# A change to a kernel

A Trainium2 kernel in raw Bass. Each change is traced through the code before it is run; then its result is given, and at the end why.

## The inputs

The reference program's inputs, by name, type and shape:

~~~text
x: float32 [64, 64, 128]
ctx_1024: float32 [64, 64, 128]
L0_xattn_Wq: float32 [128, 128]
L0_xattn_bq: float32 [128]
L0_xattn_Wk: float32 [128, 128]
L0_xattn_bk: float32 [128]
L0_xattn_Wv: float32 [128, 128]
L0_xattn_bv: float32 [128]
L0_xattn_Wo: float32 [128, 128]
L0_xattn_bo: float32 [128]
L0_ffn_router_w: float32 [128, 16]
L0_ffn_gate_w: float32 [16, 128, 128]
L0_ffn_up_w: float32 [16, 128, 128]
L0_ffn_down_w: float32 [16, 128, 128]
L1_xattn_Wq: float32 [128, 1024]
L1_xattn_bq: float32 [1024]
L1_xattn_Wk: float32 [128, 1024]
L1_xattn_bk: float32 [1024]
L1_xattn_Wv: float32 [128, 1024]
L1_xattn_bv: float32 [1024]
L1_xattn_Wo: float32 [1024, 128]
L1_xattn_bo: float32 [128]
L1_ffn_w1: float32 [512, 128]
L1_ffn_w2: float32 [128, 512]
~~~

## The kernel

This version passes the check below. Parts that the changes do not touch are left out, as marked.

~~~python
from contextlib import ExitStack
import concourse.bass as bass
from concourse import mybir
F32 = mybir.dt.float32
BF16 = mybir.dt.bfloat16
I32 = mybir.dt.int32
U32 = mybir.dt.uint32
ALU = mybir.AluOpType
ACT = mybir.ActivationFunctionType
AX = mybir.AxisListType
P = 128
S = 64
D = 128
# ... lines 14 to 19 left out
FF = 512
EPS = 1e-5
MAGIC = 12582912.0
# ... lines 23 to 50 left out
def ge(eng, sem, value):
    if isinstance(value, int) and value <= 0:
        return
    eng.wait_ge(sem, value)
def alone(eng, passed):
    eng.sem_inc(passed, 1)
class Tiles:
    def __init__(self, total, reg, const, unroll):
        self.total, self.reg, self.const, self.unroll = total, reg, const, unroll
    def at(self, off):
        k = self.const + off
        return (k if self.reg is None else self.reg * self.unroll + k), k % self.unroll
    def lap(self, off):
        k = (self.const + off) // self.unroll
        return k if self.reg is None else self.reg + k
    def has(self, off):
        return self.reg is not None or 0 <= self.const + off < self.total
# ... lines 68 to 80 left out
class Steps:
    def __init__(self, eng, sem):
        self.eng, self.sem, self.before, self.k = eng, sem, 0, 0
    def turn(self, ts, total, kinds, grouped={}):
        u = ts.unroll
        if ts.reg is None:
            self.before = sum(c * max(0, min(total, ts.const + off)) for off, c in kinds.values())
            self.before += sum(c * (max(0, min(total, ts.const + off)) // u) for off, c in grouped.values())
        else:
            self.before = sum(c * (ts.const + off) for off, c in kinds.values()) + ts.reg * (u * sum(c for _, c in kinds.values()))
            if grouped:
                self.before = self.before + sum(c * ((ts.const + off) // u) for off, c in grouped.values()) + ts.reg * sum(c for _, c in grouped.values())
        self.k = 0
    def did(self, kind, ins):
        ins.then_inc(self.sem, 1)
        self.k += 1
        self.eng.wait_ge(self.sem, self.before + self.k)
# ... lines 98 to 107 left out
def mid(ap, t):
    if isinstance(t, int):
        return ap[:, t]
    return ap[:, bass.ds(t, 1)].squeeze(1)
# ... lines 112 to 115 left out
def phase1(nc, NT, x_in, ctx_dup, consts_in, w, keep, xbuf, ybuf, later):
    x_all, idx_all, w_all, counts = keep["x_all"], keep["idx_all"], keep["w_all"], keep["counts"]
    G = 4
    NG = NT // G
    with ExitStack() as ctx:
        def sb(name, shape, dt=F32):
            return ctx.enter_context(nc.sbuf_tensor(name, shape, dt))
        def sem(name):
            return ctx.enter_context(nc.semaphore(name))
        cst = keep["cst"]
        ident = cst[:, C_ID:C_ID + P]
        wq, wk, wv, wo = (sb(f"p1_{n}", [D, D]) for n in ("wq", "wk", "wv", "wo"))
        wr = sb("p1_wr", [D, E])
        bq, bk = sb("p1_bq", [P, 1]), sb("p1_bk", [P, 1])
        bqm = sb("p1_bqm", [P, 8])
        bv, bo = sb("p1_bv", [P, D]), sb("p1_bo", [P, D])
        tri, ones = sb("p1_tri", [P, P], BF16), sb("p1_ones", [P, P], BF16)
        cT = [sb(f"p1_cT{i}", [D, 2, 2, S]) for i in range(G)]
        stat, mv_all, rstd_all = sb("p1_st", [P, NT, 6]), sb("p1_mv", [P, NT, 2]), sb("p1_rs", [P, NT])
        stat2, mv2, rstd2 = sb("p1_st2", [P, 6]), sb("p1_mv2", [P, G, 2]), sb("p1_rs2", [P, G])
        xln = [sb(f"p1_xln{i}", [P, D]) for i in range(2)]
        xT = [sb(f"p1_xT{i}", [D, P]) for i in range(2)]
        kb = [sb(f"p1_kb{i}", [P, 2, 2, S]) for i in range(2)]
# ... lines 139 to 156 left out
        idx = [sb(f"p1_idx{i}", [P, 2], I32) for i in range(G)]
        ps_s = ctx.enter_context(nc.psum_tensor("ps_s", [P, 2, 4, 2, S], F32))
        ps_p = ctx.enter_context(nc.psum_tensor("ps_p", [P, 2, 4, P], F32))
        ps_x = ctx.enter_context(nc.psum_tensor("ps_x", [P, 4, P], F32))
# ... lines 161 to 167 left out
        mv_done, rs_done, xln_done, bo_done = sem("mv_done"), sem("rs_done"), sem("xln_done"), sem("bo_done")
        turned_x, xT_done = sem("turned_x"), sem("xT_done")
        qk_mm, k_done, qm_done = sem("qk_mm"), sem("k_done"), sem("qm_done")
        v_mm, vb_done = sem("v_mm"), sem("vb_done")
        s_mm, sub_done, exp_done = sem("s_mm"), sem("sub_done"), sem("exp_done")
# ... lines 173 to 180 left out
        passed = sem("passed")
# ... lines 182 to 186 left out
        def _(sp):
# ... lines 188 to 194 left out
            def turn(ts):
                if ts.reg is None and ts.const == 2:
                    for dst, src in later:
                        sp.dma_start(dst, src).then_inc(later_in, 16)
                if ts.has(3):
                    t, p = ts.at(3)
                    ge(sp, v_mm, t - G + 1)
                    sp.dma_start(cT[p][:, :, :, :], one(ctx_dup, t)).then_inc(c_ld[p], 16)
# ... lines 203 to 205 left out
        def _(pe):
# ... lines 207 to 209 left out
            def turn(ts):
# ... lines 211 to 293 left out
        def _(act):
# ... lines 295 to 298 left out
            def turn(ts):
# ... lines 300 to 304 left out
                if ts.has(-1):
                    t, p = ts.at(-1)
                    ge(act, o_mm, t - 1)
                    for r in range(2):
                        act.wait_ge(turned_p, 2 * t + 1 + r)
                        act.activation(pT[p % 2][:, r, :, :], ps_p[:, r, :, :], ACT.Copy).then_inc(pT_done, 1)
                if ts.has(0):
                    t, p = ts.at(0)
                    p %= 2
                    for r in range(2):
                        act.wait_ge(sub_done, 2 * t + 1 + r)
                        act.activation(pr[p][:, r, :, :, :], pr[p][:, r, :, :, :], ACT.Exp, scale=D0 ** -0.5).then_inc(exp_done, 1)
                if ts.has(2):
# ... lines 318 to 321 left out
                    for r in range(2):
                        rows = slice(64 * r, 64 * r + 64)
                        last = act.activation(kb[p][rows, :, r, :], ps_q[rows, 1, :].rearrange("p (b s) -> p b s", b=2), ACT.Identity, bias=bk[rows, :])
                    last.then_inc(k_done, 1)
                    for j in range(8):
                        last = act.activation(qm[p][:, :, j, :], ps_q[:, 0, :].rearrange("p (b s) -> p b s", b=2), ACT.Identity,
                                              bias=bqm[:, j:j + 1], scale=mask[:, j:j + 1])
                    last.then_inc(qm_done, 1)
                if ts.full(LOG):
                    act.wait_ge(top_done, ts.lap(LOG) + 1)
                    act.activation(ex[:, :, :], ex[:, :, :], ACT.Exp).then_inc(rexp_done, 1)
                if ts.has(3):
                    t, p = ts.at(3)
                    act.wait_ge(turned_x, t + 1)
                    ge(act, qk_mm, t - 1)
                    act.activation(xT[p % 2][:, :], ps_x[:, 0, :], ACT.Copy).then_inc(xT_done, 1)
            turns(act, NT, BACK, AHEAD, turn, G)
        @block.gpsimd
        def _(g):
# ... lines 341 to 350 left out
            g.tensor_scalar(rstd_all[:, :], mv_all[:, :, 1], EPS, None, ALU.add).then_inc(rs_step, 1)
            g.wait_ge(rs_step, 1)
            g.wait_ge(zero_st, 48)
            g.tensor_tensor(rstd_all[:, :], rstd_all[:, :], half.broadcast_to([P, NT]), ALU.pow).then_inc(rs_done, 1)
            def turn(ts):
                steps.turn(ts, NT, {"idx": (SCAT, 1)}, {"eps2": (-2, 1)})
                if ts.full(-2):
                    q = ts.lap(-2)
                    g.wait_ge(mv2_done, q * G + G)
                    ge(g, x2_done, q * G)
                    alone(g, passed)
                    steps.did("eps2", g.tensor_scalar(rstd2[:, :], mv2[:, :, 1], EPS, None, ALU.add))
                    g.tensor_tensor(rstd2[:, :], rstd2[:, :], half.broadcast_to([P, G]), ALU.pow).then_inc(rs2_done, 1)
                if ts.has(3):
                    t, p = ts.at(3)
                    g.wait_ge(xln_done, t + 1)
                    alone(g, passed)
                    g.tensor_tensor(mid(x_all, t), mid(x_all, t), bo[:, :], ALU.add).then_inc(bo_done, 1)
                if ts.has(SCAT):
                    t, p = ts.at(SCAT)
                    g.wait_ge(idx_done, ts.lap(SCAT) + 1)
                    g.wait_ge(kept, t + 1)
                    ge(g, sc[p], ts.lap(SCAT) * 32)
                    steps.did("idx", g.tensor_copy(idx[p][:, :], mid(idx_all, t)))
                    for k in range(2):
                        alone(g, passed)
                        g.indirect_dma_start(xbuf, bass.IndirectOffsetOnAxis(ap=idx[p][:, k:k + 1], axis=0), x2_kept[p][:, :], None,
                                             bounds_check=ZERO - 1, oob_is_err=False).then_inc(sc[p], 16)
                if ts.has(KEEP):
                    t, p = ts.at(KEEP)
                    g.wait_ge(x2_done, t + 1)
                    ge(g, sc[p], ts.lap(KEEP) * 32)
                    alone(g, passed)
                    g.tensor_copy(x2_kept[p][:, :], x2[p][:, :]).then_inc(kept, 1)
                if ts.has(0):
                    t, p = ts.at(0)
                    p %= 2
                    g.wait_ge(rc_done, t + 1)
                    probs = pr[p][:, :, :, :, :].rearrange("p b j r k -> p (b j r) k")
                    g.tensor_tensor(probs, probs,
                                    rc[p][:, :].unsqueeze(2).broadcast_to([P, 16, S]), ALU.mult).then_inc(pr_done, 1)
            turns(g, NT, BACK, AHEAD, turn, G)
            for p in range(G):
                g.wait_ge(sc[p], 32 * (NT // G))
        @block.vector
        def _(v):
# ... lines 397 to 413 left out
            v.tensor_scalar(bqm[:, :], mask, bq[:, :], None, ALU.mult).then_inc(setup, 1)
# ... lines 415 to 417 left out
            v.wait_ge(rs_done, 1)
# ... lines 419 to 423 left out
            def turn(ts):
                steps.turn(ts, NT, {"max": (0, 2), "od": (-1, 1), "sum": (0, 1), "st2": (-1, 1)}, {"top": (LOG, 3), "rank": (RANK, 8)})
                if ts.has(0):
# ... lines 427 to 429 left out
                    for r in range(2):
                        v.wait_ge(s_mm, 2 * t + 1 + r)
# ... lines 432 to 434 left out
                        v.tensor_tensor(pr[p][:, r, :, :, :].rearrange("p j h k -> p (j h) k"), scores, m.unsqueeze(2).broadcast_to([P, 8, S]),
                                        ALU.subtract).then_inc(sub_done, 1)
                if ts.has(-1):
# ... lines 438 to 441 left out
                    v.scalar_tensor_tensor(oT[p % 2][:, :, :], ps_o[:, 0:2, 0:S], even, od[:, :, :], ALU.mult, ALU.add).then_inc(oT_done, 1)
                if ts.has(X2):
                    t, p = ts.at(X2)
                    v.wait_ge(rs2_done, ts.lap(X2) + 1)
                    ge(v, turned_x2, t - G + 1)
                    ge(v, kept, t - G + 1)
                    v.tensor_scalar(x2[p][:, :], mid(x_all, t), mv2[:, p, 0:1], rstd2[:, p:p + 1], ALU.subtract, ALU.mult).then_inc(x2_done, 1)
                if ts.has(0):
                    t, p = ts.at(0)
                    v.wait_ge(exp_done, 2 * t + 2)
                    ge(v, pr_done, t - 1)
                    steps.did("sum", v.reduce_sum(sm[p % 2][:, :], pr[p % 2][:, :, :, :, :].rearrange("p b j r k -> p (b j r) k"), AX.X))
                    v.reciprocal(rc[p % 2][:, :], sm[p % 2][:, :]).then_inc(rc_done, 1)
                if ts.full(LOG):
# ... lines 456 to 463 left out
                    v.tensor_tensor(ex[:, :, :], lg[:, :, :], lg[:, :, 16:17].broadcast_to([P, G, 24]), ALU.subtract).then_inc(top_done, 1)
# ... lines 465 to 469 left out
                    v.tensor_tensor(oh[:, :, :, :], iota.unsqueeze(1).unsqueeze(1).broadcast_to([P, G, 2, E]),
                                    idf[:, :, :].unsqueeze(3).broadcast_to([P, G, 2, E]), ALU.is_equal).then_inc(oh_done, 1)
                if ts.full(RANK):
# ... lines 473 to 479 left out
                    v.tensor_tensor(carry[:, :, :], ps_v[:, CT:CT + 32].rearrange("p (k e) -> p k e", k=2), carry[:, :, :], ALU.add).then_inc(rk_done, 1)
# ... lines 481 to 490 left out
                    v.tensor_scalar(group(idx_all, g, G), pos[:, :, :], drop, None, ALU.add).then_inc(idx_done, 1)
                if ts.has(1):
                    t, p = ts.at(1)
                    v.wait_ge(v_mm, t + 1)
                    ge(v, o_mm, t - 1)
                    for r in range(2):
                        rows = slice(64 * r, 64 * r + 64)
                        ins = v.tensor_tensor(
# ... lines 499 to 502 left out
                    ins.then_inc(vb_done, 1)
                if ts.has(4):
                    t, p = ts.at(4)
                    ge(v, turned_x, t - 1)
                    v.tensor_scalar(xln[p % 2][:, :], mid(x_all, t), mid(mv_all, t)[:, 0:1], mid1(rstd_all, t), ALU.subtract, ALU.mult).then_inc(xln_done, 1)
                if ts.has(-1):
                    t, p = ts.at(-1)
                    v.wait_ge(ao_mm, t + 1)
                    v.wait_ge(bo_done, t + 1)
                    v.tensor_tensor(mid(x_all, t), ps_o[:, 2, :], mid(x_all, t), ALU.add).then_inc(x1_done, 1)
# ... lines 513 to 520 left out
def phase2(nc, NT, keep, xbuf, ybuf):
# ... lines 522 to 527 left out
    with ExitStack() as ctx:
        def sb(name, shape, dt=F32):
            return ctx.enter_context(nc.sbuf_tensor(name, shape, dt))
        def sem(name):
            return ctx.enter_context(nc.semaphore(name))
# ... lines 533 to 537 left out
        past, taken, at = sb("p2_past", [P, E]), sb("p2_taken", [P, 3, E]), sb("p2_at", [P, 4])
# ... lines 539 to 545 left out
        xT = [sb(f"p2_xT{i}", [D, P]) for i in range(4)]
# ... lines 547 to 550 left out
        ps_x, ps_g, ps_h, ps_y = ([ctx.enter_context(nc.psum_tensor(f"p2_{n}{i}", [P, 512], F32)) for i in range(2)]
# ... lines 552 to 555 left out
        x_mm, xT_done, g_mm, sg_done, h_done, h_mm, hT_done, y_mm, y_done = (
            sem(n) for n in ("x_mm", "xT2_done", "g_mm", "sg_done", "h_done", "h_mm", "hT_done", "y_mm", "y_done"))
        v_step = sem("v_step2")
        passed = sem("passed")
        block = ctx.enter_context(nc.Block())
        LOAD, TX, HID, TH, DOWN, OUT = 5, 2, -1, -2, -4, -5
        BACK, AHEAD = 6, 5
        row_known, word_known = {}, {}
        def rows(ts):
# ... lines 565 to 583 left out
        def _(sp):
            sp.wait_ge(tabled, 1)
            def turn(ts):
                if ts.has(LOAD):
                    t, p = ts.at(LOAD)
                    ge(sp, x_mm, t - U + 1)
                    sp.dma_start(xe[p][:, :], xbuf[bass.ds(rows(ts), P), :]).then_inc(x_ld[p], 16)
            turns(sp, NS, BACK, AHEAD, turn, U)
        @block.gpsimd
        def _(g):
            def turn(ts):
                if ts.has(OUT):
                    t, p = ts.at(OUT)
                    g.wait_ge(y_done, t + 1)
                    g.dma_start(one(ybuf[0:NS * P, :].rearrange("(t p) d -> t p d", p=P), t), ye[p][:, :]).then_inc(y_st[p], 16)
# ... lines 599 to 602 left out
        def _(pe):
# ... lines 604 to 608 left out
            def turn(ts):
                if ts.has(0):
                    t, p = ts.at(0)
                    pe.wait_ge(xT_done, t + 1)
                    ge(pe, h_done, t - 1)
                    e = expert(ts, 0)
                    pe.matmul(ps_g[p % 2][:, 0:2 * P], xT[p % 4][:, :], gu[:, bass.ds(e * (2 * P), 2 * P)],
                              start=True, stop=True).then_inc(g_mm, 1)
                if ts.has(TX):
                    t, p = ts.at(TX)
                    pe.wait_ge(x_ld[p], (ts.lap(TX) + 1) * 16)
                    ge(pe, xT_done, t - 1)
                    pe.transpose(ps_x[p % 2][:, 0:P], xe[p][:, :], ident).then_inc(x_mm, 1)
                if ts.has(TH):
                    t, p = ts.at(TH)
                    pe.wait_ge(h_done, t + 1)
                    ge(pe, hT_done, t - 1)
                    pe.transpose(ps_h[p % 2][:, 0:P], hh[p % 4][:, :], ident).then_inc(h_mm, 1)
                if ts.has(DOWN):
                    t, p = ts.at(DOWN)
                    pe.wait_ge(hT_done, t + 1)
                    ge(pe, y_done, t - 1)
                    e = expert(ts, DOWN)
                    pe.matmul(ps_y[p % 2][:, 0:D], hT[p % 4][:, :], dn[:, bass.ds(e * D, D)], start=True, stop=True).then_inc(y_mm, 1)
            turns(pe, NS, BACK, AHEAD, turn, U)
        @block.scalar
        def _(act):
            def turn(ts):
                if ts.has(OUT):
                    t, p = ts.at(OUT)
                    act.wait_ge(y_mm, t + 1)
                    ge(act, y_st[p], ts.lap(OUT) * 16)
                    act.activation(ye[p][:, :], ps_y[p % 2][:, 0:D], ACT.Copy).then_inc(y_done, 1)
                if ts.has(0):
                    t, p = ts.at(0)
                    act.wait_ge(g_mm, t + 1)
                    ge(act, h_done, t - 1)
                    act.activation(sg[p % 2][:, :], ps_g[p % 2][:, 0:P], ACT.Silu).then_inc(sg_done, 1)
                if ts.has(TX):
                    t, p = ts.at(TX)
                    act.wait_ge(x_mm, t + 1)
                    ge(act, g_mm, t - 3)
                    act.activation(xT[p % 4][:, :], ps_x[p % 2][:, 0:P], ACT.Copy).then_inc(xT_done, 1)
            turns(act, NS, BACK, AHEAD, turn, U)
        @block.vector
        def _(v):
# ... lines 655 to 684 left out
            for k in reversed(range(PACK - 1)):
                ins = v.scalar_tensor_tensor(word[:, :] if k else table[0:1, 1, :], last, float(E), who[:, k:k + P], ALU.mult, ALU.add)
# ... lines 687 to 717 left out
            def turn(ts):
                if ts.has(HID):
                    t, p = ts.at(HID)
                    v.wait_ge(sg_done, t + 1)
                    ge(v, h_mm, t - 3)
                    v.tensor_tensor(hh[p % 4][:, :], ps_g[p % 2][:, P:2 * P], sg[p % 2][:, :], ALU.mult).then_inc(h_done, 1)
                if ts.has(TH - 1):
                    t, p = ts.at(TH - 1)
                    v.wait_ge(h_mm, t + 1)
                    ge(v, y_mm, t - 3)
                    v.tensor_copy(hT[p % 4][:, :], ps_h[p % 2][:, 0:P]).then_inc(hT_done, 1)
                if ts.reg is None and 0 <= ts.const < 7:
                    remap(ts.const)
            turns(v, NS, BACK, AHEAD, turn, U)
def phase3(nc, NT, ctxT_in, keep, ybuf, out):
    cst, x_all, idx_all, w_all = keep["cst"], keep["x_all"], keep["idx_all"], keep["w_all"]
    HP = H1 // 2
    FC = FF // P
    XI, HID, HI, RES = -2, -3, -4, -5
    BACK, AHEAD = 6, 4
    with ExitStack() as ctx:
        def sb(name, shape, dt=F32):
            return ctx.enter_context(nc.sbuf_tensor(name, shape, dt))
        def sem(name):
            return ctx.enter_context(nc.semaphore(name))
        ident = cst[:, C_ID:C_ID + P]
        wq, wk, wv, wo_raw, bq, bk, bv, bo = (keep[n] for n in ("wq", "wk", "wv", "wo", "bq", "bk", "bv", "bo"))
        wo = sb("p3_wo", [P, HP, D])
        cT = [sb(f"p3_cT{i}", [D, P]) for i in range(2)]
        idx = [sb(f"p3_idx{i}", [P, 2], I32) for i in range(2)]
        gy = [[sb(f"p3_gy{i}{k}", [P, D]) for k in range(2)] for i in range(2)]
        stat, mv, rstd = ([sb(f"p3_{n}{i}", [P, k]) for i in range(2)] for n, k in (("st", 6), ("mv", 2), ("rs", 1)))
        xln = [sb(f"p3_xln{i}", [P, D]) for i in range(2)]
        xT = [sb(f"p3_xT{i}", [D, P]) for i in range(2)]
        qT = [sb(f"p3_qT{i}", [P, HP, 2, S]) for i in range(2)]
        kb = [sb(f"p3_kb{i}", [P, HP, 2, 2, S]) for i in range(2)]
        vd = [sb(f"p3_vd{i}", [P, 2, HP, D1]) for i in range(2)]
# ... lines 755 to 765 left out
        stat4, mv4, rstd4, am, qs, ds, am2, qs2, ds2 = ([sb(f"p4_{n}{i}", [P, k]) for i in range(2)] for n, k in (
            ("st", 6), ("mv", 2), ("rs", 1), ("am", 1), ("qs", 1), ("ds", 1), ("am2", 1), ("qs2", 1), ("ds2", 1)))
        xln4, xf = sb("p4_xln", [P, D]), sb("p4_xf", [P, D])
        xi, xiT = ([sb(f"p4_{n}{i}", [P, D], BF16) for i in range(2)] for n in ("xi", "xiT"))
        hid, hf = [sb(f"p4_h{i}", [P, FF]) for i in range(2)], sb("p4_hf", [P, FF])
        hi, hiT = ([sb(f"p4_{n}{i}", [P, FC, P], BF16) for i in range(2)] for n in ("hi", "hiT"))
        y = [sb(f"p4_y{i}", [P, D]) for i in range(2)]
        ps_r = ctx.enter_context(nc.psum_tensor("p3_r", [P, 2, 512], F32))
        ps_s = ctx.enter_context(nc.psum_tensor("p3_s", [P, 2, HP, S], F32))
        ps_o = ctx.enter_context(nc.psum_tensor("p3_o", [P, 2, HP, S], F32))
        ps_x = ctx.enter_context(nc.psum_tensor("p3_x", [P, 512], F32))
        ps_w = ctx.enter_context(nc.psum_tensor("p3_w", [P, 512], F32))
        ps_xi = ps_x[:, P:P + P // 2].bitcast(BF16)
        ps_hi = ps_r[:, 1, 0:FF // 2].bitcast(BF16)
        setup = sem("setup3")
        c_ld = [sem(f"c3_ld{i}") for i in range(2)]
# ... lines 782 to 794 stand in the diff
        block = ctx.enter_context(nc.Block())
        def upto(t, more):
            return min(t + more, NT) if isinstance(t, int) else t + more
        @block.sync
        def _(sp):
            def turn(ts):
                if ts.has(2):
                    t, p = ts.at(2)
                    ge(sp, v_mm, 2 * t - 2)
                    sp.dma_start(cT[p][:, :], one(ctxT_in, t)).then_inc(c_ld[p], 16)
                if ts.has(RES):
                    t, p = ts.at(RES)
                    sp.wait_ge(y_done, t + 1)
                    sp.dma_start(one(out, t), y[p][:, :]).then_inc(st[p], 16)
            turns(sp, NT, BACK, AHEAD, turn)
            for p in range(2):
                sp.wait_ge(st[p], 16 * (NT // 2))
        @block.tensor
        def _(pe):
            pe.wait_ge(setup, 1)
# ... lines 815 to 836 stand in the diff
                    pe.wait_ge(xT_done, upto(t, 2 - HID))
                    pe.transpose(ps_xi, xi[p][:, :], idb[:, :]).then_inc(xi_mm, 1)
                if ts.has(RES):
                    t, p = ts.at(RES)
                    pe.wait_ge(hiT_done, t + 1)
                    pe.wait_ge(x3_done, upto(t, -1 - RES))
                    for c in range(FC):
                        last = pe.matmul(ps_w[:, P:2 * P], hiT[p][:, c, :], wi[1][:, P * c:P * c + P], start=(c == 0), stop=(c == FC - 1))
# ... lines 845 to 865 stand in the diff
                if ts.has(HID):
                    t, p = ts.at(HID)
                    if ts.reg is None:
                        pe.wait_ge(w_rounded, 1)
                    pe.wait_ge(xiT_done, t + 1)
                    pe.wait_ge(vd_done, 2 * upto(t, 2 - HID) - 1)
                    ge(pe, h_done, t)
                    pe.matmul(ps_r[:, 0, :], xiT[p][:, :], wi[0][:, :], start=True, stop=True).then_inc(h_mm, 1)
                if ts.has(2):
                    t, p = ts.at(2)
                    pe.wait_ge(xln_done, t + 1)
                    ge(pe, xiT_done, t - 2 + HID + 1)
                    ge(pe, xT_done, t)
                    pe.transpose(ps_x[:, 0:P], xln[p][:, :], ident).then_inc(turned_x, 1)
                if ts.has(-1):
                    t, p = ts.at(-1)
# ... lines 882 to 887 left out
                        last = pe.matmul(ps_w[:, 0:D], oT[p][:, c, :, :], wo[:, c, :], start=(c == 0), stop=(c == HP - 1))
                    last.then_inc(ao_mm, 1)
                if ts.has(HI):
                    t, p = ts.at(HI)
                    pe.wait_ge(hi_done, t + 1)
                    pe.wait_ge(vd_done, 2 * upto(t, 2 - HI))
                    ge(pe, hiT_done, t)
                    for c in range(FC):
                        last = pe.transpose(ps_hi[:, P * c:P * c + P], hi[p][:, c, :], idb[:, :])
                    last.then_inc(hi_mm, 1)
                if ts.reg is None and ts.const == 0:
                    pe.wait_ge(w_sized, 1)
                    pe.matmul(ps_w[:, 2 * P:2 * P + 2], ones, wsum[:, :], start=True, stop=True).then_inc(w_mm, 1)
            turns(pe, NT, BACK, AHEAD, turn)
        @block.scalar
# ... lines 903 to 923 stand in the diff
                    for h in range(2):
                        act.wait_ge(q_mm, 2 * t + 1 + h)
# ... lines 926 to 939 stand in the diff
                    ge(act, hi_done, t - 1)
                    act.activation(hid[p][:, :], ps_r[:, 0, :], ACT.Gelu, scale=ds[p][:, :]).then_inc(h_done, 1)
                if ts.has(2):
                    t, p = ts.at(2)
                    act.wait_ge(turned_x, t + 1)
                    ge(act, q_mm, 2 * t - 2)
                    act.activation(xT[p][:, :], ps_x[:, 0:P], ACT.Copy).then_inc(xT_done, 1)
                if ts.has(HI):
                    t, p = ts.at(HI)
                    act.wait_ge(hi_mm, t + 1)
                    ge(act, y_mm, t - 1)
                    act.activation(hiT[p][:, :, :], ps_hi, ACT.Copy).then_inc(hiT_done, 1)
            turns(act, NT, BACK, AHEAD, turn)
        @block.gpsimd
        def _(g):
            g.wait_ge(setup, 1)
# ... lines 956 to 962 stand in the diff
                    ge(g, xi_done, t - 1)
                    alone(g, passed)
                    steps.did("eps4", g.tensor_scalar(rstd4[p][:, :], mv4[p][:, 1:2], EPS, None, ALU.add))
                    g.tensor_tensor(rstd4[p][:, :], rstd4[p][:, :], half, ALU.pow).then_inc(rs4_done, 1)
                if ts.has(4):
                    t, p = ts.at(4)
                    ge(g, mixed, t - 1)
                    steps.did("idx", g.tensor_copy(idx[p][:, :], mid(idx_all, t)))
                    for k in range(2):
                        alone(g, passed)
                        g.indirect_dma_start(gy[p][k][:, :], None, ybuf, bass.IndirectOffsetOnAxis(ap=idx[p][:, k:k + 1], axis=0)
                                             ).then_inc(got[p], 16)
                if ts.has(3):
                    t, p = ts.at(3)
                    g.wait_ge(mv_done, t + 1)
                    ge(g, xln_done, t - 1)
# ... lines 979 to 984 stand in the diff
                    g.wait_ge(vd_done, 2 * t + 2)
                    ge(g, o_mm, 2 * t - 2)
# ... lines 987 to 992 stand in the diff
            for p in range(2):
                v.memset(kb[p][:, :, :, :, :], 0.0)
                v.memset(rc[p][:, :, :], 0.0)
            v.tensor_scalar(wo[:, :, :], wo_raw[:, :, :], D1 ** -0.5, None, ALU.mult).then_inc(setup, 1)
            steps = Steps(v, v_step)
            done = [0]
            def step(ins):
                ins.then_inc(w_step, 1)
                done[0] += 1
                v.wait_ge(w_step, done[0])
            def round_weights():
                v.tensor_copy(idb[:, :], ident)
                for i in range(2):
                    ins = v.tensor_reduce(wsum[:, i:i + 1], wf[i][:, :], AX.X, ALU.add, apply_absolute_value=True)
                ins.then_inc(w_sized, 1)
                v.wait_ge(w_mm, 1)
                step(v.tensor_scalar(ws[:, :], ps_w[:, 2 * P:2 * P + 2], 1.0 / (FF * D), EPS, ALU.mult, ALU.max))
                step(v.reciprocal(wrs[:, :], ws[:, :]))
                for i in range(2):
                    step(v.tensor_scalar(wr[:, :], wf[i][:, :], wrs[:, i:i + 1], MAGIC, ALU.mult, ALU.add))
                    step(v.tensor_scalar(wr[:, :], wr[:, :], -MAGIC, 1.0, ALU.add, ALU.min))
                    ins = v.tensor_scalar(wi[i][:, :], wr[:, :], -1.0, None, ALU.max)
                    if i == 0:
# ... lines 1016 to 1022 stand in the diff
                    for b in range(2):
                        v.wait_ge(s_mm, 2 * t + 1 + b)
# ... lines 1025 to 1035 stand in the diff
                    wt = mid(w_all, t)
                    steps.did("mix", v.scalar_tensor_tensor(mid(x_all, t), gy[p][0][:, :], wt[:, 0:1], mid(x_all, t), ALU.mult, ALU.add))
                    v.scalar_tensor_tensor(mid(x_all, t), gy[p][1][:, :], wt[:, 1:2], mid(x_all, t), ALU.mult, ALU.add).then_inc(mixed, 1)
                    v.wait_ge(mixed, t + 1)
                    alone(v, passed)
                    steps.did("mix", v.bn_stats(stat[p][:, :], mid(x_all, t)))
                    alone(v, passed)
                    v.bn_aggr(mv[p][:, :], stat[p][:, :]).then_inc(mv_done, 1)
                if ts.has(0):
                    t, p = ts.at(0)
                    ge(v, vb_done, t - 1)
                    v.wait_ge(exp_done, 2 * t + 2)
                    steps.did("sum", v.reduce_sum(sm[p][:, :, :], pr[p][:, :, :, :], AX.X))
                    for x in range(2):
# ... lines 1050 to 1062 stand in the diff
                    ge(v, y_done, t - 1)
# ... lines 1064 to 1073 stand in the diff
                    steps.did("xi", v.tensor_scalar(xln4[:, :], mid(x_all, t), mv4[p][:, 0:1], rstd4[p][:, :], ALU.subtract, ALU.mult))
                    steps.did("xi", v.tensor_reduce(am[p][:, :], xln4[:, :], AX.X, ALU.max, apply_absolute_value=True))
                    steps.did("xi", v.tensor_scalar(am[p][:, :], am[p][:, :], EPS, 1.0 / 127.0, ALU.max, ALU.mult))
                    ge(v, h_done, t - 1)
                    v.tensor_scalar(ds[p][:, :], am[p][:, :], ws[:, 0:1], None, ALU.mult)
                    steps.did("xi", v.reciprocal(qs[p][:, :], am[p][:, :]))
# ... lines 1080 to 1094 stand in the diff
                    steps.did("st4", v.bn_stats(stat4[p][:, :], mid(x_all, t)))
                    alone(v, passed)
                    v.bn_aggr(mv4[p][:, :], stat4[p][:, :]).then_inc(mv4_done, 1)
                if ts.reg is None and ts.const == 0:
                    round_weights()
            turns(v, NT, BACK, AHEAD, turn)
def program(nc, NT, a, out):
    xbuf = nc.dram_tensor("slots_in", [ZERO + P, D], F32).ap()
    ybuf = nc.dram_tensor("slots_out", [(slot_tiles(NT * P) + 1) * P, D], F32).ap()
    with ExitStack() as ctx:
        def sb(name, shape, dt=F32):
            return ctx.enter_context(nc.sbuf_tensor(name, shape, dt))
        keep = dict(x_all=sb("x_all", [P, NT, D]), idx_all=sb("idx_all", [P, NT, 2], I32), w_all=sb("w_all", [P, NT, 2]),
                    counts=sb("counts", [P, 2, E]), cst=sb("cst", [P, N_CONST]), gu=sb("gu", [D, E * 2 * P]), dn=sb("dn", [P, E * D]),
                    wq=sb("l1_wq", [D, H1 * D1]), wk=sb("l1_wk", [D, H1 * D1]), wv=sb("l1_wv", [D, H1 * D1]), wo=sb("l1_wo", [P, H1 // 2, D]),
                    bq=sb("l1_bq", [P, H1 // 2]), bk=sb("l1_bk", [P, H1 // 2]), bv=sb("l1_bv", [P, H1 * D1 // 2]), bo=sb("l1_bo", [P, D]))
# ... lines 1111 to 1119 left out
        HP = H1 // 2
# ... lines 1121 to 1158 left out
~~~

## The check

Each version is built for the chip and then run in the instruction-level simulator with its race detector on. The run must end, and the outputs must be finite and agree with the reference within bounds. A version can fail by a data race, a semaphore race, a deadlock, NaN or inf, wrong values, a read of memory that it has not written, or a refusal by the build. The simulator fills memory that was never written with NaN and refuses most reads of bytes that still belong to an earlier tile.

## Change 1, to the kernel above

~~~diff
--- before.py
+++ after.py
@@ -782,13 +782,13 @@
         idx_done = sem("idx3_done")
         got = [sem(f"got{i}") for i in range(2)]
         mixed, x2_done, mv_done, rs_done, xln_done = (sem(n) for n in ("mixed", "x2r_done", "mv3_done", "rs3_done", "xln3_done"))
-        turned_x, xT_done, q_mm, q_done, k_mm, k_done, v_mm, vd_done, vb_done = (
-            sem(n) for n in ("turned3_x", "xT3_done", "q3_mm", "q3_done", "k3_mm", "k3_done", "v3_mm", "vd_done", "vb3_done"))
+        turned_x, xT_done, q_mm, q_done, k_mm, k0_done, k1_done, v_mm, vd_done, vb_done = (
+            sem(n) for n in ("turned3_x", "xT3_done", "q3_mm", "q3_done", "k3_mm", "k30_done", "k31_done", "v3_mm", "vd_done", "vb3_done"))
         s_mm, sub_done, exp_done, rc_done, o_mm, oT_done, ao_mm, x3_done = (
             sem(n) for n in ("s3_mm", "sub3_done", "exp3_done", "rc3_done", "o3_mm", "oT3_done", "ao3_mm", "x3_done"))
         w_sized, w_mm, w_rounded = sem("w_sized"), sem("w4_mm"), sem("w_rounded")
-        mv4_done, rs4_done, xi_done, xi_mm, xiT_done, h_mm, h_done, hi_done, hi_mm, hiT_done, y_mm, y_done = (
-            sem(n) for n in ("mv4_done", "rs4_done", "xi_done", "xi_mm", "xiT_done", "h4_mm", "h4_done", "hi_done", "hi_mm", "hiT_done", "y4_mm", "y4_done"))
+        mv4_done, rs4_done, qs2_done, bo_done, xi_done, xi_mm, xiT_done, h_mm, h_done, hi_done, hi_mm, hiT_done, y_mm, y_done = (
+            sem(n) for n in ("mv4_done", "rs4_done", "qs2_done", "bo3_done", "xi_done", "xi_mm", "xiT_done", "h4_mm", "h4_done", "hi_done", "hi_mm", "hiT_done", "y4_mm", "y4_done"))
         st = [sem(f"out_st{i}") for i in range(2)]
         v_step, g_step, w_step = sem("v_step3"), sem("g_step3"), sem("w_step")
         passed = sem("passed")
@@ -815,22 +815,43 @@
             def turn(ts):
                 if ts.has(0):
                     t, p = ts.at(0)
-                    pe.wait_ge(k_done, 2 * t + 2)
+                    pe.wait_ge(k0_done, 2 * t + 2)
+                    pe.wait_ge(k1_done, 2 * t + 2)
                     pe.wait_ge(q_done, 2 * t + 2)
                     for b in range(2):
                         ge(pe, sub_done, 2 * t - 1 + b)
                         for c in range(HP):
                             last = pe.matmul(ps_s[:, b, c, :], kb[p][:, c, b, :, :], qT[p][:, c, b, :], start=True, stop=True)
                         last.then_inc(s_mm, 1)
-                if ts.has(-1):
-                    t, p = ts.at(-1)
-                    pe.wait_ge(vb_done, t + 1)
-                    pe.wait_ge(exp_done, 2 * t + 2)
-                    for b in range(2):
+                def head_outputs(b):
+                    if ts.has(-1):
+                        t, p = ts.at(-1)
+                        if b == 0:
+                            pe.wait_ge(vb_done, t + 1)
+                        pe.wait_ge(exp_done, 2 * t + 1 + b)
                         ge(pe, oT_done, 2 * t - 1 + b)
                         for c in range(HP):
                             last = pe.matmul(ps_o[:, b, c, :], vb[p][:, b, c, :, :], pr[p][:, b, c, :], start=True, stop=True)
                         last.then_inc(o_mm, 1)
+                if ts.has(1):
+                    t, p = ts.at(1)
+                    pe.wait_ge(xT_done, t + 1)
+                    for h in range(2):
+                        ge(pe, vd_done, 2 * t - 1 + h)
+                        ge(pe, (h_done, hiT_done)[h], t - 1 + (HID, HI)[h])
+                        for c in range(4):
+                            last = pe.matmul(ps_r[:, h, P * c:P * c + P], wq[:, P * (4 * h + c):P * (4 * h + c + 1)], xT[p][:, :], start=True, stop=True)
+                        last.then_inc(q_mm, 1)
+                head_outputs(0)
+                if ts.has(1):
+                    t, p = ts.at(1)
+                    pe.wait_ge(c_ld[p], (ts.lap(1) + 1) * 16)
+                    for h in range(2):
+                        pe.wait_ge(q_done, 2 * t + 1 + h)
+                        for c in range(4):
+                            last = pe.matmul(ps_r[:, h, P * c:P * c + P], wk[:, P * (4 * h + c):P * (4 * h + c + 1)], cT[p][:, :], start=True, stop=True)
+                        last.then_inc(k_mm, 1)
+                head_outputs(1)
                 if ts.has(HID):
                     t, p = ts.at(HID)
                     pe.wait_ge(xi_done, t + 1)
@@ -845,21 +866,9 @@
                     last.then_inc(y_mm, 1)
                 if ts.has(1):
                     t, p = ts.at(1)
-                    pe.wait_ge(xT_done, t + 1)
-                    pe.wait_ge(c_ld[p], (ts.lap(1) + 1) * 16)
-                    for h in range(2):
-                        ge(pe, vd_done, 2 * t - 1 + h)
-                        ge(pe, (h_done, hiT_done)[h], t - 1 + (HID, HI)[h])
-                        for c in range(4):
-                            last = pe.matmul(ps_r[:, h, P * c:P * c + P], wq[:, P * (4 * h + c):P * (4 * h + c + 1)], xT[p][:, :], start=True, stop=True)
-                        last.then_inc(q_mm, 1)
-                    for h in range(2):
-                        pe.wait_ge(q_done, 2 * t + 1 + h)
-                        for c in range(4):
-                            last = pe.matmul(ps_r[:, h, P * c:P * c + P], wk[:, P * (4 * h + c):P * (4 * h + c + 1)], cT[p][:, :], start=True, stop=True)
-                        last.then_inc(k_mm, 1)
                     for b in range(2):
-                        pe.wait_ge(k_done, 2 * t + 1 + b)
+                        pe.wait_ge(k0_done, 2 * t + 1 + b)
+                        pe.wait_ge(k1_done, 2 * t + 1 + b)
                         for x in range(2):
                             last = pe.matmul(ps_r[64 * x:64 * x + 64, b, :], cT[p][:, S * b:S * b + S], wv[:, 512 * x:512 * x + 512], start=True, stop=True)
                         last.then_inc(v_mm, 1)
@@ -903,21 +912,17 @@
         def _(act):
             act.wait_ge(setup, 1)
             def turn(ts):
-                for b in range(2):
-                    if ts.has(0):
-                        t, p = ts.at(0)
+                if ts.has(0):
+                    t, p = ts.at(0)
+                    for b in range(2):
                         act.wait_ge(sub_done, 2 * t + 1 + b)
                         act.activation(pr[p][:, b, :, :], pr[p][:, b, :, :], ACT.Exp).then_inc(exp_done, 1)
+                def head_outputs(b):
                     if ts.has(-1):
                         t, p = ts.at(-1)
                         act.wait_ge(o_mm, 2 * t + 1 + b)
                         ge(act, ao_mm, t - 1)
                         act.activation(oT[p][:, :, b, :], ps_o[:, b, :, :], ACT.Copy).then_inc(oT_done, 1)
-                if ts.has(HID):
-                    t, p = ts.at(HID)
-                    act.wait_ge(xi_mm, t + 1)
-                    ge(act, h_mm, t - 1)
-                    act.activation(xiT[p][:, :], ps_xi, ACT.Copy).then_inc(xiT_done, 1)
                 if ts.has(1):
                     t, p = ts.at(1)
                     ge(act, s_mm, 2 * t - 2)
@@ -926,14 +931,21 @@
                         for c in range(4):
                             last = act.activation(qT[p][:, 4 * h + c, :, :], ps_r[:, h, P * c:P * c + P], ACT.Identity, bias=bq[:, 4 * h + c:4 * h + c + 1])
                         last.then_inc(q_done, 1)
+                head_outputs(0)
+                if ts.has(1):
+                    t, p = ts.at(1)
                     for h in range(2):
                         act.wait_ge(k_mm, 2 * t + 1 + h)
                         for c in range(4):
-                            for x in range(2):
-                                rows = slice(64 * x, 64 * x + 64)
-                                last = act.activation(kb[p][rows, 4 * h + c, :, x, :], ps_r[rows, h, P * c:P * c + P].rearrange("p (b s) -> p b s", b=2), ACT.Identity,
-                                                      bias=bk[rows, 4 * h + c:4 * h + c + 1])
-                        last.then_inc(k_done, 1)
+                            last = act.activation(kb[p][0:64, 4 * h + c, :, 0, :], ps_r[0:64, h, P * c:P * c + P].rearrange("p (b s) -> p b s", b=2), ACT.Identity,
+                                                  bias=bk[0:64, 4 * h + c:4 * h + c + 1])
+                        last.then_inc(k0_done, 1)
+                head_outputs(1)
+                if ts.has(HID):
+                    t, p = ts.at(HID)
+                    act.wait_ge(xi_mm, t + 1)
+                    ge(act, h_mm, t - 1)
+                    act.activation(xiT[p][:, :], ps_xi, ACT.Copy).then_inc(xiT_done, 1)
                 if ts.has(HID):
                     t, p = ts.at(HID)
                     act.wait_ge(h_mm, t + 1)
@@ -956,7 +968,7 @@
             half = cst[:, C_HALF:C_HALF + 1]
             steps = Steps(g, g_step)
             def turn(ts):
-                steps.turn(ts, NT, {"eps4": (XI, 1), "eps": (3, 1), "idx": (4, 1)})
+                steps.turn(ts, NT, {"eps4": (XI, 1), "eps": (3, 1), "idx": (4, 1), "hi": (HI, 1)})
                 if ts.has(XI):
                     t, p = ts.at(XI)
                     g.wait_ge(mv4_done, t + 1)
@@ -979,6 +991,11 @@
                     alone(g, passed)
                     steps.did("eps", g.tensor_scalar(rstd[p][:, :], mv[p][:, 1:2], EPS, None, ALU.add))
                     g.tensor_tensor(rstd[p][:, :], rstd[p][:, :], half, ALU.pow).then_inc(rs_done, 1)
+                if ts.has(3):
+                    t, p = ts.at(3)
+                    g.wait_ge(xln_done, t + 1)
+                    alone(g, passed)
+                    g.tensor_tensor(mid(x_all, t), mid(x_all, t), bo[:, :], ALU.add).then_inc(bo_done, 1)
                 if ts.has(0):
                     t, p = ts.at(0)
                     g.wait_ge(rc_done, t + 1)
@@ -987,6 +1004,15 @@
                     g.tensor_tensor(vb[p][:, :, :, :, :].rearrange("p b c x d -> p (b c) x d"),
                                     vd[p][:, :, :, :].rearrange("p b c d -> p (b c) d").unsqueeze(2).broadcast_to([P, 2 * HP, 2, D1]),
                                     rc[p][:, :, :].unsqueeze(3).broadcast_to([P, 2 * HP, 2, D1]), ALU.mult).then_inc(vb_done, 1)
+                if ts.has(HI):
+                    t, p = ts.at(HI)
+                    g.wait_ge(qs2_done, t + 1)
+                    ge(g, hi_done, t)
+                    ge(g, hi_mm, t - 1)
+                    alone(g, passed)
+                    steps.did("hi", g.tensor_scalar(hf[:, :], hid[p][:, :], qs2[p][:, :], MAGIC, ALU.mult, ALU.add))
+                    alone(g, passed)
+                    g.tensor_scalar(hi[p][:, :, :], hf[:, :], -MAGIC, None, ALU.add).then_inc(hi_done, 1)
             turns(g, NT, BACK, AHEAD, turn)
         @block.vector
         def _(v):
@@ -1016,7 +1042,7 @@
                         step(ins)
                 ins.then_inc(w_rounded, 1)
             def turn(ts):
-                steps.turn(ts, NT, {"max": (0, 2), "sum": (0, 1), "mix": (3, 3), "st4": (-1, 1), "xi": (XI, 5), "hi": (HI, 4)})
+                steps.turn(ts, NT, {"max": (0, 2), "sum": (0, 1), "mix": (3, 2), "st4": (-1, 1), "xi": (XI, 5), "hi": (HI, 2)})
                 if ts.has(0):
                     t, p = ts.at(0)
                     ge(v, o_mm, 2 * t - 2)
@@ -1025,11 +1051,6 @@
                         steps.did("max", v.tensor_reduce(mx[p][:, b, :], ps_s[:, b, :, :], AX.X, ALU.max))
                         v.tensor_tensor(pr[p][:, b, :, :], ps_s[:, b, :, :], mx[p][:, b, :].unsqueeze(2).broadcast_to([P, HP, S]),
                                         ALU.subtract).then_inc(sub_done, 1)
-                if ts.has(RES):
-                    t, p = ts.at(RES)
-                    v.wait_ge(y_mm, t + 1)
-                    ge(v, st[p], ts.lap(RES) * 16)
-                    v.scalar_tensor_tensor(y[p][:, :], ps_w[:, P:2 * P], ds2[p][:, :], mid(x_all, t), ALU.mult, ALU.add).then_inc(y_done, 1)
                 if ts.has(3):
                     t, p = ts.at(3)
                     v.wait_ge(got[p], (ts.lap(3) + 1) * 32)
@@ -1050,13 +1071,13 @@
                         rows = slice(64 * x, 64 * x + 64)
                         last = v.reciprocal(rc[p][rows, :, x], sm[p][rows, :, :].rearrange("p b c -> p (b c)"))
                     last.then_inc(rc_done, 1)
-                if ts.has(3):
-                    t, p = ts.at(3)
-                    v.wait_ge(rs_done, t + 1)
-                    ge(v, turned_x, t - 1)
-                    v.tensor_scalar(xln[p][:, :], mid(x_all, t), mv[p][:, 0:1], rstd[p][:, :], ALU.subtract, ALU.mult).then_inc(xln_done, 1)
-                    v.wait_ge(xln_done, t + 1)
-                    steps.did("mix", v.tensor_tensor(mid(x_all, t), mid(x_all, t), bo[:, :], ALU.add))
+                if ts.has(1):
+                    t, p = ts.at(1)
+                    ge(v, s_mm, 2 * t - 2)
+                    for h in range(2):
+                        v.wait_ge(k_mm, 2 * t + 1 + h)
+                        v.tensor_tensor(kb[p][64:128, 4 * h:4 * h + 4, :, 1, :], ps_r[64:128, h, :].rearrange("p (c b s) -> p c b s", c=4, b=2),
+                                        bk[64:128, 4 * h:4 * h + 4].unsqueeze(2).unsqueeze(3).broadcast_to([64, 4, 2, S]), ALU.add).then_inc(k1_done, 1)
                 if ts.has(HI):
                     t, p = ts.at(HI)
                     v.wait_ge(h_done, t + 1)
@@ -1064,10 +1085,23 @@
                     steps.did("hi", v.tensor_reduce(am2[p][:, :], hid[p][:, :], AX.X, ALU.max, apply_absolute_value=True))
                     steps.did("hi", v.tensor_scalar(am2[p][:, :], am2[p][:, :], EPS, 1.0 / 127.0, ALU.max, ALU.mult))
                     v.tensor_scalar(ds2[p][:, :], am2[p][:, :], ws[:, 1:2], None, ALU.mult)
-                    steps.did("hi", v.reciprocal(qs2[p][:, :], am2[p][:, :]))
-                    steps.did("hi", v.tensor_scalar(hf[:, :], hid[p][:, :], qs2[p][:, :], MAGIC, ALU.mult, ALU.add))
-                    ge(v, hi_mm, t - 1)
-                    v.tensor_scalar(hi[p][:, :, :], hf[:, :], -MAGIC, None, ALU.add).then_inc(hi_done, 1)
+                    v.reciprocal(qs2[p][:, :], am2[p][:, :]).then_inc(qs2_done, 1)
+                if ts.has(RES):
+                    t, p = ts.at(RES)
+                    v.wait_ge(y_mm, t + 1)
+                    ge(v, st[p], ts.lap(RES) * 16)
+                    v.scalar_tensor_tensor(y[p][:, :], ps_w[:, P:2 * P], ds2[p][:, :], mid(x_all, t), ALU.mult, ALU.add).then_inc(y_done, 1)
+                if ts.has(3):
+                    t, p = ts.at(3)
+                    v.wait_ge(rs_done, t + 1)
+                    ge(v, turned_x, t - 1)
+                    v.tensor_scalar(xln[p][:, :], mid(x_all, t), mv[p][:, 0:1], rstd[p][:, :], ALU.subtract, ALU.mult).then_inc(xln_done, 1)
+                if ts.has(1):
+                    t, p = ts.at(1)
+                    ge(v, vb_done, t - 1)
+                    for b in range(2):
+                        v.wait_ge(v_mm, 2 * t + 1 + b)
+                        v.tensor_tensor(vd[p][:, b, :, :], ps_r[:, b, :], bv[:, :], ALU.add).then_inc(vd_done, 1)
                 if ts.has(XI):
                     t, p = ts.at(XI)
                     v.wait_ge(rs4_done, t + 1)
@@ -1080,15 +1114,10 @@
                     steps.did("xi", v.tensor_scalar(xf[:, :], xln4[:, :], qs[p][:, :], MAGIC, ALU.mult, ALU.add))
                     ge(v, xi_mm, t - 1)
                     v.tensor_scalar(xi[p][:, :], xf[:, :], -MAGIC, None, ALU.add).then_inc(xi_done, 1)
-                if ts.has(1):
-                    t, p = ts.at(1)
-                    ge(v, vb_done, t - 1)
-                    for b in range(2):
-                        v.wait_ge(v_mm, 2 * t + 1 + b)
-                        v.tensor_tensor(vd[p][:, b, :, :], ps_r[:, b, :], bv[:, :], ALU.add).then_inc(vd_done, 1)
                 if ts.has(-1):
                     t, p = ts.at(-1)
                     v.wait_ge(ao_mm, t + 1)
+                    v.wait_ge(bo_done, t + 1)
                     v.tensor_tensor(mid(x_all, t), ps_w[:, 0:D], mid(x_all, t), ALU.add).then_inc(x3_done, 1)
                     v.wait_ge(x3_done, t + 1)
                     alone(v, passed)
~~~

### Trace

1. Hunks, in order.
   - Semaphores: `k_done` splits into `k0_done`/`k1_done`; `qs2_done` and `bo_done` are new.
   - PE: the q and k matmuls move ahead of the xi transpose, with the two halves of the head output between them; v waits on both k semaphores.
   - ACT: both exps come first, then q, oT half 0, k rows 0:64, oT half 1, xiT.
   - GpSimd: Steps gains `"hi": (HI, 1)`; the `bo` add on `x_all` and the rounding through `hf` into `hi` arrive.
   - DVE: counts change to mix 2, hi 2; RES moves after HI; k rows 64:128 arrive; xln moves later, vd earlier than XI; x3 waits on `bo_done`.

2. Positions in turn i.
   - PE: scores i, q i+1, out(i-1,0), k i+1, out(i-1,1), xi i-3, y i-5, v i+1, h i-3, x-transpose i+2, ao i-1, hi i-4.
   - ACT: exp i, q i+1, oT0, k0 i+1, oT1, xiT i-3, gelu i-3, xT i+2, hiT i-4.
   - DVE: max i, mix i+3, sum i, k1 i+1, HI i-4, RES i-5, xln i+3, vd i+1, XI i-2, x3 i-1.
   - GpSimd: eps4 i-2, idx i+4, eps i+3, bo i+3, vb i, hi i-4.

3. `ps_r` is two banks of 512 fp32, with h or b choosing the bank.
   - q, t=i+1: `ge(pe, vd_done, 2 * t - 1 + h)`. At t=5, h=0 this is 9, which is tile 4, b=0.
   - `(h_done, hiT_done)[h]` must reach t-4 and t-5. At t=5 (turn 4) the last h matmul was tile 0 in turn 3, and h_done≥1 covers it. At t=6 the last hi transpose was tile 0 in turn 4, and hiT_done≥1 covers it.
   - k waits `q_done, 2 * t + 1 + h` per bank.
   - v waits both k semaphores at 2t+1+b, so both readers of bank b are finished.
   - h waits `vd_done, 2 * upto(t, 2 - HID) - 1`, which for t=i-3 is 2i+3: tile i+1, b=0. The hi transpose waits 2(i+2), both halves.
   Every overwrite of these two banks has its wait.

4. Can ACT and DVE collide in a bank while reading k? Both are released by the same `k_mm` value and read bank h together. ACT takes `ps_r[0:64, h, ...]`, quadrants 0 and 1; DVE takes `ps_r[64:128, h, :]`, quadrants 2 and 3. The Trainium skill's PSUM page states that collisions are per bank × 32-partition quadrant, and that different quadrants of one bank ran clean. No PE write enters the bank until both increments, by step 3.

5. Is the k1 operand right? `kb` is [P, HP, 2, 2, S]; `[64:128, 4h:4h+4, :, 1, :]` is [64,4,2,64]. The source splits 512 as c=4, b=2, s=64, and `bk` broadcasts to the same shape. Only one input is in PSUM, the output is fp32 SBUF, and everything starts at partition 64. Three free dimensions also occur in the `oh` instruction. Value and place match the old x=1 copy, and ACT keeps x=0. The opposite halves remain zero from the memsets, which precede `setup`; PE waits for that before the matmul that releases k1. Reuse of `kb[p]` waits `s_mm, 2 * t - 2`, scores of tile t-2, on DVE and, through the q section, on ACT.

6. Head outputs. With t=i-1, half 0 waits vb_done≥t+1 and exp_done≥2t+1; half 1 waits exp_done≥2t+2. The PSUM halves are separate banks, reused after `oT_done` 2t-1+b, the same half of tile t-1. `pr[p]` is rewritten by DVE only after `o_mm, 2 * t - 2`. `oT[p]` waits `ao_mm, t - 1`, tile t-2. Each half closes on its own count.

7. `ps_x`: the xi transpose waits `xT_done, upto(t, 2 - HID)`, i+2, meaning tile i+1 has been read. The x transpose waits xiT_done≥i-2, tile i-3. In the tail, where no x transpose exists, the h matmul's `xiT_done` wait separates successive xi transposes. `ps_w`: the y matmul waits x3_done≥i-1, tile i-2. The ao waits stand in lines left out; they are unchanged. DVE still runs RES before x3 in a turn, so a y_done wait there can be met.

8. At turn 0 the weight-sum matmul writes `ps_w`, and DVE reads it at the end of turn 0. Could ao of tile 0 overwrite early? It needs oT of tile 0, which ACT makes after exp of tile 1, which needs DVE's max of turn 1, after `round_weights()`. The reordered ACT stream strengthens this.

9. The `x_all` move. DVE writes the mix, waits `mixed`, runs the statistics, then xln increments `xln_done`. GpSimd waits `xln_done, t + 1` before adding `bo`, so neither the statistics nor the normalisation sees it. The next DVE access to that tile is x3, four turns later, behind `bo_done, t + 1`. Does GpSimd see `bo` loaded? The load is in lines left out; GpSimd waits on `setup` from DVE, which reads the sibling `wo_raw` with no wait of its own in the phase. Nothing printed shows `bo` late.

10. The `hi` move. g waits qs2_done≥t+1, which follows DVE's wait on `h_done`, so `hid[p]` and `qs2[p]` are ready. `hf` is single: `ge(g, hi_done, t)` retires the previous reader. `hi[p]` waits `hi_mm, t - 1`, tile t-2. The two operations are separated by `steps.did`.
   - `hid[p]` refill: gelu waits `hi_done, t - 1`, so g's read of tile t-2 is finished. DVE's write of `qs2[p]` for tile t needs h_done≥t+1, which comes after that gelu, so it is ordered too.
   - `ds2` lost its following step wait. Its read in RES waits `y_mm`, which descends from hiT, hi_mm, hi_done and qs2_done, the last incremented by the reciprocal after ds2 on strict-FIFO DVE. Its reuse waits `y_done, t - 1`.
   - Operands are all SBUF, so the GpSimd ban on PSUM is respected. The arithmetic with MAGIC is the old pair, with fp32 `hf` between; the skill's ordinary GpSimd elementwise path computes in fp32.

11. Step counts. DVE: mix has one scalar_tensor_tensor and bn_stats, 2; hi has the reduce and the scaling, 2; xi has xln4, reduce, scale, reciprocal, xf, 5; max 2, sum 1, st4 1. GpSimd: eps4, eps, idx, hi, one each. All agree with the dictionaries.

12. xln no longer has a DVE wait after it. `mv[p]` is rewritten two turns later by bn_aggr, after several waited DVE steps. `xln[p]` reuse waits `turned_x, t - 1`. `rstd[p]` reuse on g waits `xln_done, t - 1`. `vd[p]` waits `vb_done, t - 1`, tile t-2.

13. Deadlock, turn i.
   - DVE k1 needs k_mm, which needs q_done (ACT after exp i, itself after DVE max i) and out(i-1,0), which needs vb of tile i-1 from g's turn i-1.
   - DVE HI needs gelu of i-4, from ACT's turn i-1.
   - DVE RES needs y of i-5, which needs hiT from ACT's turn i-1, hi from g's turn i-1, x3 from DVE's turn i-1, and PE's items before it: xi i-3 needs DVE XI of turn i-1.
   - DVE xln needs g eps of turn i, after DVE mix i. g bo waits xln; g vb waits sum i; g hi waits HI. All are earlier in DVE's turn.
   - DVE vd needs v, which needs k0 (ACT after oT0) and k1, already issued.
   - DVE x3 needs ao, after h (xiT, vd) and the x transpose (xln of i+2, turn i-1).
   - PE hi i-4 waits g hi, which waits nothing later in PE's turn; ACT hiT follows.
   No edge returns. At the ends, g's idx for tile 0 is at turn -4 and xln for tile 0 at -3; RES for NT-1 is at NT+4, with `upto` capping the counts at NT. Turn 0's `w_sized`/`w_mm` exchange comes after all else on both engines.

14. Each new semaphore is raised only by compute instructions of one engine and only rises, so no wait can be met by a different increment.

15. Weighing: no fault was found. The riskiest new access is the simultaneous ACT and DVE read of one `ps_r` bank, closed by disjoint quadrants, and by v waiting on both `k0_done` and `k1_done`. Residual risk lies in the `bo` load and the ao waits in lines left out. The forecast is that the version passes.

Verdict before the run: it passes the check (chance of passing: 85 in 100).

### Result

The version failed with a data race.

~~~text
PsumBankConflict: PSUM bank conflict (core 0): PE WRITE(p3_w) and the earlier DVE READ(p3_w) both use PSUM bank 7, partitions 0-31, and nothing orders them: the earlier instruction is DVE instruction #1979 and engine PE is only synchronized with DVE instructions through #1978.
Prior Instruction I-11315 : DVE TensorScalarPtr wait:S[out_st1]>=224 out=[dt.float32@p4_y1_set:[[128, 128], [1, 128]]] in=[dt.float32@p3_w_set+128:[[512, 128], [1, 128]], dt.float32@p4_ds21_set:[[1, 128], [1, 1]], dt.float32@x_all_set+3712:[[4096, 128], [1, 128]]] op0=AluOpType.mult reverse0=False op1=AluOpType.add reverse1=False apply_transpose=False is_tensor_scalar_addr=False is_scalar_tensor_tensor=True is_tensor_tensor_scan=False negate_second_output=False  update:S[y4_done]++1
Current Instruction I-8523 :  PE Matmult wait:S[x3_done]>=32 out=[dt.float32@p3_w_set+128:[[512, 128], [1, 128]]] in=[dt.bfloat16@p4_wi1_set:[[512, 128], [1, 128]], dt.bfloat16@p4_hiT0_set:[[512, 128], [1, 128]]] start_tensor_calc=True stop_tensor_calc=False tile_size=(128, 128) tile_position=(0, 0) 
~~~

## Trying a fix

The DVE read is RES of tile 29: `x_all` offset 3712 = 29 × 128, `p4_y1`. The PE write is the y matmul of tile 30 (`p4_hiT0`, `x3_done>=32`). `upto(t, -1 - RES)` asks for t+4, capped at NT = 32. Up to tile 28 this x3 follows RES t-1 on DVE; in the tail it does not. Tile 29 is saved by PE's earlier `xi_done` wait for tile 31. Tiles 30 and 31 rely on `hiT_done`, whose chain reaches DVE only at `qs2_done`, instruction #1978. Moving RES after HI put the read at #1979, outside that chain; formerly RES t-1 preceded HI t. PE must wait for `y_done` of tile t-1; waiting at the y matmul keeps DVE's new order.

~~~diff
--- before.py
+++ after.py
@@ -862,4 +862,5 @@
                     pe.wait_ge(hiT_done, t + 1)
                     pe.wait_ge(x3_done, upto(t, -1 - RES))
+                    ge(pe, y_done, t)
                     for c in range(FC):
                         last = pe.matmul(ps_w[:, P:2 * P], hiT[p][:, c, :], wi[1][:, P * c:P * c + P], start=(c == 0), stop=(c == FC - 1))
~~~

`y_done` at t means that RES of tile t-1 has finished reading `ps_w`, so tiles 30 and 31 are both ordered. RES t-1 runs in DVE's turn before PE's y of tile t and needs only the previous `y_mm`, so no cycle arises. Later `y_done` increments follow the new `y_mm`, hence the wait, so the semaphore stays safe. The remaining risk is a fault hidden in the tail or in lines left out, such as the ao waits. Chance of passing: 90 in 100.

The patched version passed the check.

The run confirms that the added wait orders the `ps_w` writes of the tail; the patched version was not run on a chip. The patch cures the fault. Where `x3_done` is uncapped, its wait already implies the new one, so the change's orders all stay and no needed overlap is given up. Putting RES back before HI would also mend it, but would undo one move of the change. That #1978 raises `qs2_done` is inferred from code order, not printed. The try's "needs only the previous `y_mm`" leaves out that RES of tile t-1 also waits on `st[p]`, for the store of tile t-3, and follows DVE's earlier work; none of that needs y of tile t, so there is still no cycle.

## Why change 1 failed

A bank's next writer needs an order after its last reader; the Trainium skill's PSUM page makes a PE write beside a DVE read in one bank × quadrant a `PSUM_COLLISION`. Before the change DVE itself raised `hi_done`, after RES in its own stream, so `hiT_done` carried that order. A chip is exposed too: the matmul overwrites the columns being read. How often the timing meets it is not run.

The trace in hindsight. Step 7 went wrong: "the y matmul waits x3_done≥i-1, tile i-2". That is the uncapped value, taken as if it held in every turn. It was also never asked which DVE instruction had ordered the RES read before the change. Step 13 wrote that `upto` caps the counts at NT, but used this only to exclude deadlock, not to ask what the weakened wait still protects.

The printed code suffices: the y matmul of tile NT-2 waits for x3 of the last tile, which DVE runs two turns before RES of tile NT-3. The `hiT_done` wait then had to be followed back, through step 10's own chain, to a place in DVE's new order.

Step 15's "no fault was found" falls with it, and its riskiest access was the wrong one.

To carry over. When a reader of a buffer, here a PSUM bank, moves behind the increment that indirectly released the buffer's next writer, rebuild that writer's ordering for every turn. In the last turns, take every capped wait at its capped value and remove the stages that have run out.
